# A change to a kernel

A Trainium2 kernel in raw Bass. Each change is traced through the code before it is run; then its result is given, and at the end why.

## The inputs

The reference program's inputs, by name, type and shape:

~~~text
x: float32 [8, 128, 512]
ctx_4096: float32 [8, 128, 512]
pos_BxS2: int32 [8, 128]
mask_BxSxS2_ik0: int32 [8, 128, 128]
mask_1x1xSxS2_ff0: float32 [1, 1, 128, 128]
mask_SxS2_bk0: bool [128, 128]
g_xattn: float32 [4]
g_ffn: float32 [4]
L0_xattn_Wq: float32 [512, 4096]
L0_xattn_Wk: float32 [512, 1024]
L0_xattn_Wv: float32 [512, 1024]
L0_xattn_Wo: float32 [4096, 512]
L0_ffn_base_W: float32 [512, 512]
L0_ffn_gate_W: float32 [28, 512]
L0_ffn_lora_A: float32 [28, 8, 512]
L0_ffn_lora_B: float32 [28, 512, 8]
L1_xattn_q_proj_w: float32 [4096, 512]
L1_xattn_k_proj_w: float32 [1024, 512]
L1_xattn_v_proj_w: float32 [1024, 512]
L1_xattn_o_proj_w: float32 [512, 4096]
L1_xattn_q_norm_w: float32 [128]
L1_xattn_k_norm_w: float32 [128]
L1_ffn_qweight: int32 [512, 512]
L1_ffn_scales: float32 [8192, 1]
L1_ffn_zeros: float32 [8192, 1]
L1_ffn_bias: float32 [512]
L2_xattn_w_q: float32 [512, 512]
L2_xattn_w_k: float32 [128, 512]
L2_xattn_w_v: float32 [128, 512]
L2_xattn_w_out: float32 [512, 512]
L2_ffn_gate_w: float32 [16, 512]
L2_ffn_w_gate_up: float32 [16, 256, 512]
L2_ffn_w_down: float32 [16, 512, 128]
L2_ffn_shared_w_gate_up: float32 [1024, 512]
L2_ffn_shared_w_down: float32 [512, 512]
L3_xattn_Wq: float32 [4096, 512]
L3_xattn_Wk: float32 [1024, 512]
L3_xattn_Wv: float32 [1024, 512]
L3_xattn_Wo: float32 [512, 4096]
L3_xattn_q_norm_w: float32 [128]
L3_xattn_k_norm_w: float32 [128]
L3_ffn_gate_w: float32 [8, 512]
L3_ffn_gate_b: float32 [8]
L3_ffn_expert_w: float32 [8, 512, 512]
L3_ffn_expert_b: float32 [8, 512]
~~~

## The kernel

This version passes the check below. Parts that the changes do not touch are left out, as marked.

~~~python
from collections import defaultdict
from contextlib import ExitStack
import numpy as np
import concourse.bass as bass
from concourse import mybir
F32 = mybir.dt.float32
F32R = mybir.dt.float32r
I32 = mybir.dt.int32
U8 = mybir.dt.uint8
BF16 = mybir.dt.bfloat16
ALU = mybir.AluOpType
ACT = mybir.ActivationFunctionType
# ... lines 13 to 15 left out
T = NB * P
# ... lines 17 to 19 left out
R = 4
# ... lines 21 to 30 left out
E3 = 8
TOP2 = 2
TILES2 = TOP2 * T // P + E2 - 1
TILES3 = T // P + E3 - 1
CLEAR = 512
BATCHES = ((0, 6), (6, NB))
EXTRA2, EXTRA3 = TILES2 - E2, TILES3 - E3
OVER = T // P - 1
XW = D + 3
ROWS3 = 7
# ... lines 41 to 61 left out
    def of(self, key):
        return self.sem, self.by * (self.numbers.get(key, 0) if self.counting else self.numbers[key])
# ... lines 64 to 75 left out
class Schedule:
# ... lines 77 to 83 left out
        self.order = []
# ... lines 85 to 92 left out
    def need(self, rows, i, order, kind="float"):
        numbers = [self.asked + m for m in range(len(rows))]
        self.asked += len(rows)
        self.plan.extend((i, order, n, half, kind, row) for n, row in zip(numbers, rows)
                         for half in range(2 if kind in ("float", "quantised") else 1))
# ... lines 98 to 284 left out
    def ffn3(self, done_at, _):
# ... lines 286 to 297 left out
        for t in range(TILES3):
# ... lines 299 to 385 left out
        for n, order in enumerate((13, 14, 17, 18, 20, 21, 22)):
# ... lines 387 to 436 left out
def build(nc, io, out, sublayers=8):
    with ExitStack() as ctx:
# ... lines 439 to 459 left out
        S = sb("S", [P, 2, HG])
# ... lines 461 to 509 left out
        before, ones = (mid[:, k * P:(k + 1) * P] for k in range(2, 4))
# ... lines 511 to 626 left out
        rope_in = [signal(f"rope{b}", 16) for b in range(NB)]
# ... lines 628 to 708 left out
        def weight3_in(t):
            if t < E3:
                return x_in[t].of("w")
            return (*weight_in, rope_in[ROWS3])[(t - E3) % 5].of((3, t))
        rows3 = [rows_last[:, cols(k, XW)] for k in range(ROWS3)]
# ... lines 714 to 1050 left out
        def scalar_program(act):
# ... lines 1052 to 1065 left out
            def late_constants(part):
# ... lines 1067 to 1070 left out
                elif part == 1:
# ... lines 1072 to 1172 left out
            def exp2(c):
# ... lines 1174 to 1176 left out
                elif c < 2:
# ... lines 1178 to 1185 left out
            def turn_p2(c):
# ... lines 1187 to 1190 left out
                elif c % 2 == 0 and plan.lent[2 + p][1]:
# ... lines 1192 to 1269 left out
            def load_rows2(t):
                if t > 3:
                    act.wait_ge(*rows_turned.of((2, t - 4)))
                elif t == 2:
                    act.wait_ge(*ln_turned.of(("ffn2", NB - 1)))
                elif t == 0:
                    act.wait_ge(*tabled.of("y_rows2"))
                    for b in range(NB):
                        act.wait_ge(*rope_in[b].of(("slots", TOP2 - 1)))
# ... lines 1279 to 1318 left out
            def turn3(t):
# ... lines 1320 to 1322 left out
                elif t == 0:
# ... lines 1324 to 1334 left out
        def vector_program(dve):
# ... lines 1336 to 1406 left out
            def project(layer, u):
# ... lines 1408 to 1413 left out
                if kind == "norm":
# ... lines 1415 to 1417 left out
                    elif layer == 3:
# ... lines 1419 to 1422 left out
                elif kind == "rope":
# ... lines 1424 to 1427 left out
                    if u < NB:
                        dve.wait_ge(*rope_in[b].of(0))
# ... lines 1430 to 1480 left out
            def mask(layer, u):
# ... lines 1482 to 1492 left out
                elif k in S_reader:
# ... lines 1494 to 1782 left out
            def collect2(b):
                if b == 0:
                    dve.wait_ge(*comb_made.of("ffn2"))
                dve.wait_ge(*rope_in[b].of((2, TOP2 - 1)))
                for k in range(TOP2):
                    add_to_x(b, collected2[:, (TOP2 * b + k) % places2, :], per_row2[7 + k][:, b:b + 1], ("ffn2", b, k))
            def up(n):
# ... lines 1790 to 1795 left out
                elif n > 1:
# ... lines 1797 to 1805 left out
            def down(n):
                e, half = plan.steps2[n]
                for j in range(HB):
                    b = half * HB + j
                    dve.wait_ge(*down_done.of((n, j)))
                    if e == 0:
                        dve.wait_ge(*rope_in[b].of(("slots", TOP2 - 1)))
# ... lines 1813 to 1917 left out
            def apply3(t):
                row = rows3[t % ROWS3]
                dve.wait_ge(*row_in3[t % ROWS3].of((3, t)))
                if t > 1:
                    dve.wait_ge(*rows_turned.of(t - 2))
                elif t == 0:
# ... lines 1924 to 1926 left out
            def tile3(t):
                row = rows3[t % ROWS3][:, 0:D]
# ... lines 1929 to 1945 left out
        def pool_program(pool):
# ... lines 1947 to 1949 left out
            def rope(b):
                if b == 0:
                    pool.wait_ge(*small["pos"].of(0))
                pool.indirect_dma_start(out=tables[:, b, :], out_offset=None, in_=io["rope"],
                                        in_offset=bass.IndirectOffsetOnAxis(ap=pos[:, b:b + 1], axis=0)
                                        ).then_inc(*rope_in[b].now(0))
# ... lines 1956 to 1969 left out
            def project(layer, u):
# ... lines 1971 to 1980 left out
                elif kind == "rope":
# ... lines 1982 to 1992 left out
            def turn_q2(b):
# ... lines 1994 to 1998 left out
                elif plan.lent[b][1]:
# ... lines 2000 to 2024 left out
                W3 = W[:, k, :].rearrange("p (r k) -> p r k", r=R)
                pool.wait_ge(*rden_done.of((layer, u)))
                pool.tensor_tensor(W3, W3, rden[:, k, :].unsqueeze(2).to_broadcast([P, R, P]), ALU.mult
                                   ).then_inc(*probs.now((layer, u)))
            def split_p(layer, u):
                k = unit(layer, u)[3]
                pool.wait_ge(*pT_hi.of((layer, u)))
                pool.tensor_tensor(heads_first(pT[1][:, :]), by_block(W[:, k, :]), heads_first(f32(pT[0][:, :])), ALU.subtract
                                   ).then_inc(*p_split.now((layer, u)))
            def scatter2(b):
                batch = [high > b for _, high in BATCHES].index(True)
                pool.wait_ge(*slot_made.of(("ffn2", batch)))
                if b == 0:
                    pool.wait_ge(*cleared.of(E2 * T // CLEAR - 1))
                    pool.wait_ge(*onehot_made.of("numbers"))
                pool.wait_ge(*rstd_done.of(("ffn2", b)))
                for k in range(TOP2):
                    pool.indirect_dma_start(out=slots_x, in_=X[:, b, :], in_offset=None,
                                            out_offset=bass.IndirectOffsetOnAxis(ap=slot2_i[:, k, b:b + 1], axis=0)
                                            ).then_inc(*rope_in[b].now(("slots", k)))
            def fetch_weights2(t):
                if t == E2:
                    pool.wait_ge(*tabled.of("weights2"))
                    pool.wait_ge(*weight2_in(t - 4))
                pool.wait_ge(*tile_done.of((2, t - 4)))
                pool.indirect_dma_start(out=raw2[:, t % 4, :], out_offset=None, in_=io["experts2"],
                                        in_offset=bass.IndirectOffsetOnAxis(ap=weight2_i[:, t - E2:t - E2 + 1], axis=0)
                                        ).then_inc(*weight_in[t % 4].now((2, t)))
            def fetch_rows2(t):
                if t == E2:
                    pool.wait_ge(*tabled.of("y_rows2"))
                pool.wait_ge(*rows_turned.of((2, t - 4)))
                pool.indirect_dma_start(out=rows2[t % 4], out_offset=None, in_=slots_x,
                                        in_offset=bass.IndirectOffsetOnAxis(ap=row2_i[:, t - E2:t - E2 + 1], axis=0)
                                        ).then_inc(*rows_in[t % 4].now((2, t)))
            def gather2(b):
                if b == 0:
                    for t in range(TILES2 - 2, TILES2):
                        pool.wait_ge(*y_stored[t % 2].of((2, t)))
                    pool.wait_ge(*tile_done.of((2, TILES2 - 1)))
                for k in range(TOP2):
                    place = TOP2 * b + k
                    if place >= places2:
                        pool.wait_ge(*x_add.of(("ffn2", (place - places2) // TOP2, k)))
                    pool.indirect_dma_start(out=collected2[:, place % places2, :], out_offset=None, in_=slots_y,
                                            in_offset=bass.IndirectOffsetOnAxis(ap=y_row2_i[:, k, b:b + 1], axis=0)
                                            ).then_inc(*rope_in[b].now((2, k)))
            def scatter3(b):
                pool.wait_ge(*slot_made.of(b))
                if b == 0:
                    pool.wait_ge(*row_normed.of((2, TILES2 - 1)))
                pool.wait_ge(*onehot_made.of("numbers"))
                pool.wait_ge(*rstd_done.of(("ffn3", b)))
                pool.indirect_dma_start(out=slots_x, out_offset=bass.IndirectOffsetOnAxis(ap=slot3_i[:, b:b + 1], axis=0),
                                        in_=X[:, b, :], in_offset=None).then_inc(*scattered[b % 4].now(b))
            def fetch_rows3(t):
                if t == 0:
                    pool.wait_ge(*tabled.of("static_rows"))
                    for b in range(NB - 4, NB):
                        pool.wait_ge(*scattered[b % 4].of(b))
                    pool.wait_ge(*qkv.of((3, len(plan.units[3]) - 1)))
                if t == E3:
                    pool.wait_ge(*tabled.of("extra_rows"))
                if t >= ROWS3:
                    pool.wait_ge(*rope_in[t % ROWS3].of(("out", t - ROWS3)))
                row = static3_i[:, t:t + 1] if t < E3 else row3_i[:, t - E3:t - E3 + 1]
                pool.indirect_dma_start(out=rows3[t % ROWS3], out_offset=None, in_=slots_x,
                                        in_offset=bass.IndirectOffsetOnAxis(ap=row, axis=0)
                                        ).then_inc(*row_in3[t % ROWS3].now((3, t)))
            def fetch_weights3(j):
                t = E3 + j
                if j == 0:
                    pool.wait_ge(*tabled.of("weights"))
                    pool.wait_ge(*attn_out.of((3, len(plan.units[3]) - 1)))
                if j > 4:
                    pool.wait_ge(*tile_done.of(j - 5))
                    pool.wait_ge(*weight3_in(t - 5))
                sem = (*weight_in, rope_in[ROWS3])[j % 5]
                pool.indirect_dma_start(out=weight3(t), out_offset=None, in_=io["experts"],
                                        in_offset=bass.IndirectOffsetOnAxis(ap=weight3_i[:, j:j + 1], axis=0)
# ... lines 2105 to 2112 stand in the diff
                                        ).then_inc(*rope_in[t % ROWS3].now(("out", t)))
            prologue()
            parts = {"rope": rope, "ln_stats": ln_stats, "split": split, "project": project, "split_q": split_q, "probs": normalise_p, "split_p": split_p,
                     "turn_q2": turn_q2, "group_v2": group_v2, "sum2": sum2, "scatter2": scatter2,
                     "fetch_weights2": fetch_weights2, "fetch_rows2": fetch_rows2, "gather2": gather2, "scatter3": scatter3,
                     "fetch_rows3": fetch_rows3, "fetch_weights3": fetch_weights3, "tile3": tile3}
            for name, args in plan.order:
                if name in parts:
                    parts[name](*args)
        def sync_program(sync):
            def raw_free(item, m):
                if item["before"][m] is None:
                    return
                before = plan.items[item["before"][m]]
                if before["kind"] == "quantised" and item["raws"][m] == before["raws"][1]:
                    sync.wait_ge(*dequant.of(("scale", before["id"])))
                else:
                    sync.wait_ge(*piece_lo[before["engine"]].of(before["id"]))
            def load(i):
                item = plan.items[i]
                kind, row, part = item["kind"], item["row"], cols(item["half"], HALF)
                k = item["raws"][0]
                raw_free(item, 0)
                if kind == "quantised":
                    sync.dma_start(raw[:, k, :].bitcast(I32), io["quant"][row][:, part]).then_inc(*landed[k].now(i))
                    raw_free(item, 1)
                    sync.dma_start(raw[:, item["raws"][1], :], io["zeros"][row][:, part]
                                   ).then_inc(*landed[item["raws"][1]].now(i))
                    if scales_in.made:
                        sync.wait_ge(*dequant.of(("scale", i - 1)))
                    else:
                        sync.wait_ge(*roped_v.of((0, len(plan.units[0]) - 1)))
                    sync.dma_start(scales[item["half"]], io["scales"][row][:, part]).then_inc(*scales_in.now(i))
                elif kind == "routers":
                    sync.dma_start(raw[:, k, 0:CH * E2], io["routers"]).then_inc(*landed[k].now(i))
                elif kind == "ctx":
                    sync.dma_start(raw[:, k, :], io["ctxT"][row]).then_inc(*landed[k].now(i))
                else:
                    sync.dma_start(raw[:, k, :], io["pieces"][row][:, part]).then_inc(*landed[k].now(i))
            def store_p(layer, u):
                k = unit(layer, u)[3]
                sync.wait_ge(*blocks_made.of((layer, u)))
                if p_loaded[k].made:
                    sync.wait_ge(p_loaded[k].sem, p_loaded[k].by * p_loaded[k].made)
                sync.dma_start(between_p[k].rearrange("(p n) -> p n", p=P), S[:, k, :]).then_inc(*p_stored[k].now((layer, u)))
            def load_p(layer, u):
                k = unit(layer, u)[3]
                sync.wait_ge(*p_stored[k].of((layer, u)))
                sync.dma_start(W[:, k, :].rearrange("p (i n) -> p i n", i=BLOCKS),
                               between_p[k].rearrange("(i p n) -> p i n", i=BLOCKS, p=P)).then_inc(*p_loaded[k].now((layer, u)))
            def store_q(layer, u):
                k = unit(layer, u)[3]
                sync.wait_ge(*q_blocks.of((layer, u)))
                if q_loaded[k].made:
                    sync.wait_ge(q_loaded[k].sem, q_loaded[k].by * q_loaded[k].made)
                sync.dma_start(between_q[k].rearrange("(p n) -> p n", p=P), q_turns).then_inc(*q_stored[k].now((layer, u)))
            def load_q(layer, u):
                k = unit(layer, u)[3]
                sync.wait_ge(*q_stored[k].of((layer, u)))
                if u > NB:
                    sync.wait_ge(*q_low.of((layer, u - 1)))
                    sync.wait_ge(*kT_lo.of((layer, u - 1)))
                elif layer == 1:
                    sync.wait_ge(*ffn0_done.of(NB - 1))
                elif layer == 3:
                    sync.wait_ge(*v_group2.of((NB - 1, G - 1)))
                    sync.wait_ge(*logits.of(("ffn2", NB - 1)))
                sync.dma_start(q_in[:, :, :], between_q[k].rearrange("(i p n) -> p i n", i=BLOCKS, p=P)
                               ).then_inc(*q_loaded[k].now((layer, u)))
            def fill_tables():
                last = max(i["id"] for i in plan.items if i["kind"] == "quantised")
                sync.wait_ge(*dequant.of(("scale", last)))
                sync.dma_start(tables[:, :, :], io["groupcols"].partition_broadcast(P)).then_inc(*cols_in.now(0))
            def clear_slots(n):
                sync.dma_start(slots_x[n * CLEAR:(n + 1) * CLEAR, :], io["zero"]).then_inc(*cleared.now(n))
            def fill_dispatch2():
                sync.wait_ge(*qk_turned.of(NB - 1))
                sync.dma_start(qk[:, 0:2 * P], io["ranking"]).then_inc(*consts2_in[0].now(0))
                sync.wait_ge(*v_group2.of((NB - 1, G - 1)))
                sync.dma_start(dispatch[:, 0:DISPATCH2], io["dispatch2"]).then_inc(*consts2_in[1].now(0))
# ... lines 2193 to 2213 left out
            for done in (*landed, *p_stored, *p_loaded, *q_stored, *q_loaded, scales_in, cols_in, cleared, *consts2_in, dispatch_in, *y_stored, *scattered, *rows_in, *weight_in, *x_in, *small.values(), *rope_in):
# ... lines 2215 to 2279 left out
    number, extra, over = np.arange(E2), np.arange(EXTRA2), np.arange(OVER)
# ... lines 2281 to 2332 left out
    out = nc.dram_tensor("out_x", (NB, P, D), F32, kind="ExternalOutput").ap()
# ... lines 2334 to 2336 left out
~~~

## The check

Each version is built for the chip and then run in the instruction-level simulator with its race detector on. The run must end, and the outputs must be finite and agree with the reference within bounds. A version can fail by a data race, a semaphore race, a deadlock, NaN or inf, wrong values, a read of memory that it has not written, or a refusal by the build. The simulator fills memory that was never written with NaN and refuses most reads of bytes that still belong to an earlier tile. The race detector takes semaphore waits and drains, with what follows from them, as order. Queue order serves between TensorE's matmuls and transposes, except in the row-tile case below; on another engine it does not order a compute instruction's write after an earlier compute instruction's read, whatever the distance. It also counts as data races, when nothing orders them, two engines on one PSUM bank and 32-partition quadrant, reads included; two matmuls from different row tiles of one tiling mode into one bank and quadrant; and two Pool instructions in which different Q7 cores both read or both write the same 16 partitions, the cores being counted from each operand's start partition. A wait on an engine's compute instruction covers its earlier compute instructions. Most reads of SBUF or PSUM bytes last written under another tensor's name are refused, padding included.

## Change 1, to the kernel above

~~~diff
--- before.py
+++ after.py
@@ -2105,8 +2105,9 @@
                                         ).then_inc(*sem.now((3, t)))
             def tile3(t):
                 pool.wait_ge(*row_out.of(t))
-                if t:
-                    pool.wait_ge(*rope_in[(t - 1) % ROWS3].of(("out", t - 1)))
+                if t == TILES3 - 1:
+                    for s in range(E3):
+                        pool.wait_ge(*rope_in[s % ROWS3].of(("out", s)))
                 row = rows3[t % ROWS3]
                 pool.indirect_dma_start(out=out_rows, in_=row[:, 0:D], in_offset=None,
                                         out_offset=bass.IndirectOffsetOnAxis(ap=row[:, D + 2:D + 3].bitcast(I32), axis=0)
~~~

### Trace

1. The only hunk is in `tile3`. It removes `if t: pool.wait_ge(*rope_in[(t - 1) % ROWS3].of(("out", t - 1)))`. It adds, for `t == TILES3 - 1` only, eight waits on `("out", s)` for s = 0..7, on semaphores rope_in[0..6] and rope_in[0] again. The indirect scatter from rows3[t % 7] to DRAM `out_rows` and its increment are unchanged. No shape or allocation changes.

2. Do the new waits name increments that exist? `("out", s)` is incremented by `.then_inc(*rope_in[t % ROWS3].now(("out", t)))` at t = s, so s = 7 goes to rope_in[0], matching `s % ROWS3`. TILES3 = T//P + 7, so with T//P of at least 2 the last t is above 7 and all eight were issued earlier on the same queue. No cycle arises: scatters 0..7 depend on nothing later. Deadlock is closed.

3. Can two increments on one semaphore now be in flight together? Tiles 0 and 7 share rope_in[0]. Before tile 7's scatter, its row must be fetched, and `fetch_rows3` has `if t >= ROWS3: pool.wait_ge(*rope_in[t % ROWS3].of(("out", t - ROWS3)))`. At t = 7 that waits for out 0; at t = 8, for out 1; at the last t, for out t-7. Tile t's scatter follows its own fetch through `row_out.of(t)`, so each semaphore has one scatter outstanding. The Trainium skill asks for one semaphore per in-flight DMA slot, and that holds here. Semaphore race is closed.

4. Is the SBUF source safe? The scatter of tile t reads rows3[t % 7]; the next writer of that place is the fetch at t + 7, which waits for out t. The `row_out.of(t)` wait before the scatter remains. No new source hazard.

5. What did the removed wait order? Scatter t-1 landed before scatter t was issued, for every t, so all writes into `out_rows` formed a chain. Now tile 1 waits only for row_out of 1 and can be issued with out 0 still landing; likewise tiles 2 to 6. A middle tile such as 9 is ordered only behind out 2 and earlier, through the fetch waits; outs 3 to 8 can overlap with it. At the last tile the eight new waits cover outs 0..7, not the extra tiles just before it.

6. Does anything else order these writes? All leave on the Pool queue, but the Trainium skill says that two DMAs through the same queue are not ordered in their writes and that only a completion semaphore orders them. The waits on row_out order the computed inputs, not the landing of earlier scatters.

7. Question: can tiles name the same row of `out_rows`? If all destinations were distinct the removal would be harmless; `scatter3` issues scatters to `slots_x` without waiting for one another, with a slot for each token. Here TILES3 * P = T + 7 * 128 rows are sent, while `out` is made as `(NB, P, D)`, which is T rows. The call has no bounds argument that would drop rows. If `out_rows` is a view of that output, at least 896 writes repeat a row.

8. Could all repeats stay inside one tile? There are always T//P - 1 extra tiles, enough for the worst routing. With more even routing some have no tokens of their own, yet each still scatters 128 rows to indices taken from column D + 2 of gathered rows. Those rows come from `slots_x`, where `scatter3` put each token's X row with its columns. A filler row therefore carries another tile's token destination. The definition of `out_rows` and the row tables are left out, so a spare dump row cannot be excluded; filler from several tiles would meet in that row too.

9. Does the new final wait repair this? It orders the last tile behind the eight static tiles. Neighbouring static tiles, and the first extra tile against the last static tile, stay unordered. Equal data in a repeated row would not remove the unordered write pair; different data would let a stale value survive.

10. Weighing: semaphores, deadlock and source reuse close. The open fault is unordered DRAM writes by up to seven in-flight scatters whose rows repeat. A wrong value depends on which write lands last, so the race is expected to be met first. The remaining doubt is the hidden row tables. Forecast: a data race on `out_rows`.

Verdict before the run: it fails with a data race (chance of passing: 17 in 100).

### Result

The version failed with a data race.

~~~text
RaceCondition: Single-core race (core 0)
WRITE(out_x) without proper synchronization with prior op WRITE(out_x) that updates rope6 to 112, but this WRITE only waited on rope6 >= 96. Both are SDMA packets (numbered per (queue, engine) ring, over the whole run, in the order their producers registered them): prior is packets on SWDGE queue 0 (qPoolDynamic) engines 0,1,2,3,4,5,6,7,8,9,10,11,12,13,14,15 (#113 on engine 0); current is packets on SWDGE queue 0 (qPoolDynamic) engines 0,1,2,3,4,5,6,7,8,9,10,11,12,13,14,15 (#114 on engine 0): the two DMAs spray these bytes over their engines differently (or the simulator does not know which en [cut]
Prior Instruction I-36621 :  PL DMACopy out=[dt.float32@out_x_set:[[512, 1024], [1, 512]]] in=[dt.float32@rows_last_set+3090:[[4096, 128], [1, 512]], dt.int32@rows_last_set+3604:[[4096, 128], [1, 1]], R[Pool_last_index_36619]] queue=qPoolDynamic mode=Copy oob_is_err=True cce_op=AluOpType.bypass single_packet=False ant_dge_precooked=False  update:S[rope6]+=16
Current Instruction I-36633 :  PL DMACopy out=[dt.float32@out_x_set:[[512, 1024], [1, 512]]] in=[dt.float32@rows_last_set:[[4096, 128], [1, 512]], dt.int32@rows_last_set+514:[[4096, 128], [1, 1]], R[Pool_last_index_36631]] queue=qPoolDynamic mode=Copy oob_is_err=True cce_op=AluOpType.bypass single_packet=False ant_dge_precooked=False  update:S[rope0]+=16
~~~

## Trying a fix

Step 5 found it. Offsets 3090 = 6 * 515 and 0 are places 6 and 0: tiles 13 and 14. After five earlier increments, rope6 reaches 96 at out 6 and 112 at out 13. The added loop stops at out 7. Extra tiles need one barrier, then a chain.

~~~diff
--- before.py
+++ after.py
@@ -2106,7 +2106,9 @@
             def tile3(t):
                 pool.wait_ge(*row_out.of(t))
-                if t == TILES3 - 1:
+                if t == E3:
                     for s in range(E3):
                         pool.wait_ge(*rope_in[s % ROWS3].of(("out", s)))
+                elif t > E3:
+                    pool.wait_ge(*rope_in[(t - 1) % ROWS3].of(("out", t - 1)))
                 row = rows3[t % ROWS3]
                 pool.indirect_dma_start(out=out_rows, in_=row[:, 0:D], in_offset=None,
~~~

Tile 8 now follows all eight static scatters, and each later extra tile follows its predecessor, so tile 14 waits for rope6 >= 112. All awaited scatters are issued earlier, so no cycle arises, and no count or allocation changes. Static tiles still lack the removed wait. The reported pair is the last one, which suggests that static pairs are ordered by the fetch waits or disjoint; the left-out order and row tables leave that as the main risk. Chance of passing: 79 in 100.

The patched version passed the check.

The run confirms that the barrier at tile 8 and the chain after it remove the reported race in the simulator; it was not run on a chip. The patch cures the reported pair, and gives up the change's overlap among the extra tiles. The static tiles stay without the removed wait; whether they overlap depends on where the left-out order puts the fetches. That they are ordered or disjoint was a guess at left-out lines; the barrier and the chain were not tried apart.

## Why change 1 failed

Two of these Pool scatters whose destinations share a row need a wait that proves the first one's full completion, or an explicit drain on Pool, before the second is issued. The Trainium skill's page on DMA states that the same queue or engine does not order their writes. Before the change, the wait for `("out", t - 1)` gave that order to every neighbouring pair of tiles.

On a chip these writes are unordered too. Whether a result would suffer depends on whether the repeated rows carry equal data, which is not printed.

The trace in hindsight. The forecast was right. Step 5 decided it: the eight waits cover outs 0 to 7, "not the extra tiles just before it". Step 7's count gave the overlap: 15 × 128 − 1024 = 896. The count does not say which tiles hold the repeats.

Step 7's "a slot for each token" and step 8's account of filler rows rest on left-out tables. Step 8's doubt about "a spare dump row" is settled, since the message shows `out_x` with exactly 1024 rows. Step 5's "only" for tile 9, and for tile 1 with "likewise tiles 2 to 6", also rests on left-out lines, as does the "up to seven in-flight scatters" of step 10: the fetches of later tiles wait on the same queue, and where `plan.order` puts them is not printed. Step 9 lists "Neighbouring static tiles" as unordered. The patched version adds no wait between them and passes, so that pairing is not shown to be a fault.

To carry over. When a chain of waits between DMA scatters to one DRAM tensor is thinned, list for each scatter the earlier ones still in flight that may name the same row. Check that a wait covers each, directly or through an earlier scatter's wait, the immediate predecessor included.
